# A change to a kernel

A Trainium2 kernel in raw Bass. Each change is traced through the code before it is run; then its result is given, and at the end why.

## The inputs

From the reference program:

~~~python
kernel_name = 'mk_xattn_ffn_d2_seqx_r4_af35d9'
~~~

The reference program's inputs, by name, type and shape:

~~~text
x: float32 [1, 2048, 256]
ctx_1024: float32 [1, 1601, 256]
mask_Bx1x1xS2_ff1: float32 [1, 1, 1, 1601]
mask_BxS2_bf0: bool [1, 1601]
L0_xattn_wq: float32 [256, 256]
L0_xattn_bq: float32 [256]
L0_xattn_wk: float32 [256, 256]
L0_xattn_bk: float32 [256]
L0_xattn_wv: float32 [256, 256]
L0_xattn_bv: float32 [256]
L0_xattn_wo: float32 [256, 256]
L0_xattn_bo: float32 [256]
L0_ffn_g_shared: float32 [256]
L0_ffn_W1_s: float32 [2, 256, 1024]
L0_ffn_b1_s: float32 [2, 1024]
L0_ffn_W2_s: float32 [2, 1024, 256]
L0_ffn_b2_s: float32 [2, 256]
L0_ffn_g_routed: float32 [256]
L0_ffn_W1_r: float32 [8, 256, 1024]
L0_ffn_b1_r: float32 [8, 1024]
L0_ffn_W2_r: float32 [8, 1024, 256]
L0_ffn_b2_r: float32 [8, 256]
L0_ffn_centroids: float32 [256, 8]
L1_xattn_Wq: float32 [256, 256]
L1_xattn_bq: float32 [256]
L1_xattn_Wk: float32 [256, 256]
L1_xattn_bk: float32 [256]
L1_xattn_Wv: float32 [256, 256]
L1_xattn_bv: float32 [256]
L1_xattn_Wo: float32 [256, 256]
L1_xattn_bo: float32 [256]
L1_ffn_theta: float32 [256, 256]
L1_ffn_phi: float32 [256, 256]
L1_ffn_theta_noise: float32 [256, 256]
L1_ffn_phi_noise: float32 [256, 256]
~~~

## The kernel

This version passes the check below. Parts that the changes do not touch are left out, as marked.

~~~python
import concourse.bass as bass
from concourse import mybir
from contextlib import ExitStack
F32 = mybir.dt.float32
BF16 = mybir.dt.bfloat16
F16 = mybir.dt.float16
U8 = mybir.dt.uint8
ALU = mybir.AluOpType
ACT = mybir.ActivationFunctionType
AX = mybir.AxisListType
P = 128
S = 2048
# ... lines 13 to 21 left out
NC = S // CH
TPC = CH // P
GROUP = 32
QH = P // GROUP
NQ = H // QH
# ... lines 27 to 31 left out
E_S, E_R = 2, 8
NE = E_S + E_R
HID = 1024
HT = HID // P
KCH = [(n, min(CH, KV - n)) for n in range(0, KV, CH)]
BCH = [(n, CH) for n in range(0, KV - CH, CH)] + [(KV - 66, 66)]
K_STACK = [0, 0, 1]
Q_STACK = [0, 1, 0]
SHIFT_ROW = HD * len(K_STACK)
MASK_ROW = SHIFT_ROW + PARTS
STACK = MASK_ROW + PARTS
WSCALE = 64.0
QSCALE = 4.0
FAR = 65504.0
MASKED = 4e9 / FAR
SAFE_SCORE = 68.0
LAMBDA = 3.0
PIECE = DH * HID // 2
HPIECE = PIECE // 2
EARLY = 2
PRE_LOADS = 16 * 6
AHEAD = 2
KEYS_AHEAD = 2
HB = 4
V_MORE = (0,)
V_LATE = 2
PROJECTION_AT = 226240
# ... lines 59 to 65 stand in the diff
T = 128
COPIED = (1, 2, 3, 5, 6, 7)
MAX_STEPS = 2 * S // T + E_R - 1
SLOTS = (MAX_STEPS + 3) * T
FILLS = 14
WARM = 24
LN_EPS = 1e-5
RMS_EPS = float(2.0 ** -23)
ROUND = 1.5 * 2.0 ** 23
PAIRS = 2 * (KT - 1) + 1
PACKED = PAIRS - 1
S_RING = 2
BANKS = 8
P_RING = 3
# ... lines 80 to 89 stand in the diff
def m_of(t):
    return KLAST if t == KT - 1 else P
def side_pieces(layer):
    order = []
    for c in range(NC + 1):
        done, ahead = c >= 1, c + 1 < NC
        turns = [("turn", c + 1, 0), ("turn", c + 1, 1)] if ahead else []
        outs = [("out", c - 1, 0), ("out", c - 1, 1)] if done else []
        asked = [("query", c + 1, 0), ("query", c + 1, 1)] if ahead else []
        back = [("xturn", c - 1, 0), ("xturn", c - 1, 1)] if done else []
# ... lines 100 to 112 stand in the diff
    for b in range(2):
        for j in range(QH):
            eng.dma_start(wo[GROUP * j + HD * b:GROUP * j + HD * (b + 1), :, :],
                          w.wo.rearrange("(i b j r) n -> b j r i n", i=DH, b=2, j=QH)[b, j]).then_inc(wo_loaded, 16)
    with nc.allow_non_contiguous_dma("a bias per row of values"):
        for b in range(2):
            for j in range(QH):
                eng.dma_start(bvp[GROUP * j + HD * b:GROUP * j + HD * (b + 1), :],
                              w.bv.rearrange("(i b j r) -> b j r i", i=DH, b=2, j=QH)[b, j]).then_inc(bv_loaded, 16)
def attention(nc, g, layer):
    w = g.attn[layer]
    first = layer == 0
    at = side_pieces(layer)
    with ExitStack() as es:
        sb = lambda name, shape, dt: es.enter_context(nc.sbuf_tensor(f"{name}_{layer}", shape, dt))
        sem = lambda name: nc.alloc_semaphore(name=f"{name}_{layer}")
        kraw = sb("kst", [P, H // 2, KV + 1], F32)
        kst = kraw[:].bitcast(F16)
        v = sb("v", [P, KT, NQ, QH, GROUP], F32)
        prob = sb("prob", [P, P_RING, QH, CH], F32)
        late_base = nc.sbuf_base
        late = sb("late", [P, 14 * CH], F32)
        xn = sb("xn", [P, TPC, D], F32)
        xpT = sb("xpT", [P, PARTS, DH, CH], F16)
        qraw = sb("qparts", [P, DH, PARTS, CH], F32)
        qparts = qraw[:].bitcast(F16)[:, :, :, 0:CH]
        scratch_base = nc.sbuf_base
        scratch = sb("scratch", [P, CH], F32)
        amat = nc.alloc_sbuf_tensor_at(f"amat_{layer}", [P, DH, P], F16, offset=scratch_base)
        maskparts = nc.alloc_sbuf_tensor_at(f"maskparts_{layer}", [KT, PARTS, P], F16, offset=scratch_base + DH * P * 4)
# ... lines 143 to 149 left out
        bqk = g.bqk[layer]
# ... lines 151 to 165 left out
        inverse = sb("inverse", [P, CH // GROUP], F32)
        lastexp = sb("lastexp", [P, CH // GROUP], F32)
        vlast = sb("vlast", [P, DH, 2], F32)
        if first:
            gains = sb("gains", [P, 2, DH], F32)
            centp = sb("centp", [P, DH, 2, 2 * E_R], F16)
            logit = sb("logit", [P, TPC, 2 * E_R], F32)
# ... lines 173 to 191 left out
        kparts = nc.alloc_sbuf_tensor_at(f"kparts_{layer}", [P, DH, PARTS, KV + 1], F16, offset=late_base)
        zrow = late[0:2 * PARTS * H, 13 * CH:14 * CH].bitcast(F16)[:, 0:CH]
        hpk = late[:, 0:2 * CH].rearrange("p (i s) -> p i s", i=2)
        osum = late[:, 2 * CH:3 * CH]
        spread = late[:, 3 * CH:4 * CH]
        square = [osum, spread]
        on = late[:, 4 * CH:6 * CH].rearrange("p (i d) -> p i d", d=D)
        if first:
            piece = [late[:, 6 * CH:7 * CH], late[:, 7 * CH:8 * CH], more[:, 0:CH]]
# ... lines 201 to 205 left out
        else:
# ... lines 207 to 209 left out
            back = g.ctxT[:].rearrange("p h k -> p (h k)")[:, 0:GATHERS * D].rearrange("p (n d) -> p n d", d=D)
# ... lines 211 to 226 left out
        mask_stored, shift_stored, b_loaded, q_stored = (sem(n) for n in ("mask_stored", "shift_stored", "b_loaded", "q_stored"))
# ... lines 228 to 239 left out
        last_projected, last_ready, last_exp, last_spread = (
            sem(n) for n in ("last_projected", "last_ready", "last_exp", "last_spread"))
# ... lines 242 to 244 left out
        side_done, side_free = sem("side_done"), sem("side_free")
# ... lines 246 to 268 left out
        m_gathered, m_mask, m_loaded, m_scored, m_topped, m_part, m_parts, m_stored, m_weight, m_step, m_kstored, m_qloaded = (
            sem(f"m_{n}") for n in ("gathered", "mask", "loaded", "scored", "topped", "part", "parts", "stored", "weight", "step", "kstored", "qloaded"))
        block = es.enter_context(nc.Block())
        keys = [("k", o, n) for o in range(DH) for n in range(len(KCH))]
        bounds = [("y", o, n) for o in range(DH) for n in range(len(BCH))]
        queries = [("q", o, 0) for o in range(DH)]
        jobs = keys + queries + bounds if first else keys + bounds + queries
        job = {name: n for n, name in enumerate(jobs)}
        done_before = 0 if first else KEYS_AHEAD
        highs = [j for j in jobs if j[0] != "y"]
        high = {name: n for n, name in enumerate(highs)}
        NCT = DH * len(KCH) if first else 0
        def safe_is_off(eng):
            eng.wait_ge(flag_step, 4)
            return eng.If(eng.value_load(g.safe[:], min_val=0, max_val=1) == 0)
        def lanes_of(a, s):
            return slice(HALF * a + s, HALF * a + SHIFT_ROW, len(K_STACK))
        def stack_rows(dram, part, quad, k0, k1):
            o, half = quad // 2, quad % 2
            rows = dram[part, o * P:(o + 1) * P, k0:k1]
            return rows.rearrange("(r t i a) k -> t a r i k", r=HD, t=2, a=2)[half]
        def unit_of(name, c, i):
            return {"out": NQ * (c + 1) + i, "turn": NQ * (c - 1) + (first or c == 1), "query": NQ * (c - 1) + (2 if c == 1 and not first else 1 + i + first),
                    "xturn": NQ * (c + 1) + 2,
                    "logit": NQ * (c + 1) + 3, "wave": NQ * (c + 1) + 2 + min(i, 1), "last": NQ * c + i}[name]
        def packed_half(j):
# ... lines 295 to 300 stand in the diff
            u = unit_of(name, c, i)
            return outp[(u + 1) % 2][:, at[name, c, i] % 2, :] if u < UNITS else tailbank[at[name, c, i] % len(tailbank)]
        def packed(c, i):
            return scratch[:] if i == 0 and c % 2 else hpk[:, i, :]
        def loads_of(u):
            b, n = u % Q_RING, u // Q_RING
            return Q_FIRST[b] + Q_LOADS * n if b < NQ else Q_LOADS * (n + 1)
        def sides_before(u):
            return sum(unit_of(*name) < u for name in at)
        def piece_of(k):
            e = (E_R, E_R + 1, *range(E_R))[k // 8]
            return e, k // 2 % 4, k % 2
        def stored_by(i, k):
            return 16 * len(range(i, k, C_RING))
        def beside(b):
            return v[:].rearrange("p t (i b) j n -> p t b i j n", b=2)[:, :, b, :, :, HD * (1 - b):HD * (2 - b)]
        def operands(c):
            return g.xhl[:, c] if c == NC - 1 else xhl
        def load_keys(eng, quad, groups):
            for s in groups:
                for jj in range(QH):
                    h = quad * QH + jj
                    o, j = divmod(h, BLOCK_HEADS)
                    eng.dma_start(kst[lanes_of(h % 2, s), h // 2, 0:KV],
                                  kparts[j:P:BLOCK_HEADS, o, K_STACK[s], 0:KV]).then_inc(k_loaded[quad], 16)
        def load_first_queries(eng, u, s, heads):
# ... lines 327 to 339 left out
        def _(sp):
# ... lines 341 to 343 left out
            def store_queries(c, parts):
                for o in parts:
                    sp.wait_ge(side_free, at["query", c, o] + 1)
# ... lines 347 to 361 left out
            def load_cut(k):
                e, q, half = piece_of(k)
                if q < DH:
                    src = g.w1_of(e)[q * P:(q + 1) * P, half * HPIECE:(half + 1) * HPIECE]
                    sp.dma_start(piece[k % C_RING], src).then_inc(piece_loaded[k % C_RING], 16)
                else:
                    r0 = (q - DH) * PIECE // 2 + half * HPIECE // 2
                    src = g.w2_of(e)[r0:r0 + HPIECE // 2, :]
                    sp.dma_start(piece[k % C_RING].rearrange("p (t n) -> p t n", n=D),
# ... lines 371 to 381 left out
            def store_operands(c):
                sp.wait_ge(side_free, at["xturn", c, 1] + 1)
# ... lines 384 to 420 left out
            sp.dma_start(g.mask_dram[0:PARTS, 0:three].rearrange("p (n k) -> p n k", k=CH),
                         ones.unsqueeze(1).broadcast_to([PARTS, KV // CH, CH])).then_inc(mask_stored, 16)
            sp.dma_start(g.mask_dram[0:PARTS, three:KV], ones[:, 0:KV - three]).then_inc(mask_stored, 16)
# ... lines 424 to 435 left out
            sp.dma_start(g.mask_dram[PARTS:2 * PARTS, 0:whole].rearrange("p (t k) -> t p k", k=P),
                         maskparts[0:KT - 1, :, :]).then_inc(mask_stored, 16)
            sp.dma_start(g.mask_dram[PARTS:2 * PARTS, whole:KV].unsqueeze(0),
                         maskparts[KT - 1:KT, :, 0:KLAST]).then_inc(mask_stored, 16)
            sp.wait_ge(k_split, len(KCH))
            load_keys(sp, 0, range(2))
            sp.wait_ge(mask_stored, 16 * 4)
# ... lines 443 to 558 left out
        def _(pool):
# ... lines 560 to 563 left out
            if first:
# ... lines 565 to 571 left out
                nc.gpsimd.affine_select(out=g.lane[:], in_=g.lane[:], compare_op=ALU.is_ge, fill=0.0, base=0,
                                        pattern=[[-GROUP, QH]], channel_multiplier=1).then_inc(sel_ready, 1)
                pool.wait_ge(sel_ready, 3)
                nc.gpsimd.affine_select(out=g.lane[:], in_=g.lane[:], compare_op=ALU.is_ge, fill=0.0, base=HD - 1,
                                        pattern=[[GROUP, QH]], channel_multiplier=-1).then_inc(sel_ready, 1)
# ... lines 577 to 590 left out
            def root_of_variance(c, ready, done):
                pool.wait_ge(ready, c + 1)
                nc.gpsimd.tensor_tensor(rstd[:], mv[:, :, 1], g.expo[:], ALU.pow).then_inc(done, 1)
# ... lines 594 to 651 left out
            with safe_is_off(pool):
                for c in range(1, NC):
                    if not first:
# ... lines 655 to 657 left out
                        for n in range(GATHERS):
                            gather(pool, back, c, n, m_gathered)
# ... lines 660 to 691 left out
        def _(act):
# ... lines 693 to 697 left out
            def scale_bias():
                loaded(wq_loaded, 32)
                nc.scalar.activation(bqrow[:, 1, :], bqrow[:, 0, :], ACT.Copy, scale=1.0 / LAMBDA).then_inc(brow_ready, 1)
# ... lines 701 to 704 left out
            def high_weights():
                loaded(wq_loaded, 32)
                nc.scalar.activation(wqp[:, 0], wq, ACT.Copy, scale=QSCALE).then_inc(wq_high, 1)
# ... lines 708 to 741 left out
            def table_of_exponentials():
                nc.scalar.activation(warm[0:1, 0:1], bqk[0:1, 0, 0:1], ACT.Exp, scale=0.0)
            if first:
# ... lines 745 to 747 left out
                for n in range(len(KCH)):
                    high_part("k", 1, n)
                act.wait_ge(v_cleared, 2)
                for o in range(DH):
                    high_part("q", o, 0)
                for t in range(V_MORE[layer], KT):
                    if t == KT - V_LATE:
                        table_of_exponentials()
                    values(t)
            else:
                for n in range(len(KCH)):
                    high_part("k", 1, n)
                act.wait_ge(k_split, len(KCH))
                load_keys(act, 0, range(2, len(K_STACK)))
                table_of_exponentials()
                act.wait_ge(v_cleared, 2)
                for t in range(V_BEFORE):
                    values(t)
                untangle_queries()
                for t in range(V_BEFORE, V_BETWEEN):
                    values(t)
                for o in range(DH):
                    high_part("q", o, 0)
                act.wait_ge(q_split, 1)
                for s in range(len(Q_STACK)):
                    load_first_queries(act, 0, s, range(2, QH))
                for t in range(V_BETWEEN, KT):
# ... lines 775 to 781 stand in the diff
                    G, t = u * PAIRS + n, u * KT + n // 2
                    act.wait_ge(scores_done, G + 1)
                    if n % 2 == 0 and t >= P_RING:
                        act.wait_ge(pv_done, t - P_RING + 1)
                    nc.scalar.activation(prob[:, t % P_RING, 2 * (n % 2):2 * (n % 2) + 2, :],
                                         score[G % S_RING], ACT.Exp, scale=0.25).then_inc(exp_done, 1)
                    if u and n == 0:
                        last_exponentials(u - 1)
            last_exponentials(UNITS - 1)
            if first:
                act.wait_ge(g.b1_loaded, 16)
                nc.scalar.activation(g.b1[0:1, 1, 0:1], g.b1[0:1, 0, 0:1], ACT.Gelu)
                for k in range(EARLY * HT):
                    act.wait_ge(early_hidden, k + 1)
                    if k >= HB:
                        act.wait_ge(early_split, k - HB + 1)
                    for dst in (g.hid[:, k % HB, :], g.hh[:, k // HT, k % HT, :]):
                        nc.scalar.activation(dst, banks[:, HB + k % HB, :], ACT.Gelu, bias=g.b1[:, 0, k % HT:k % HT + 1],
                                             scale=1.0 / WSCALE).then_inc(early_gelu, 1)
            if not first:
                def root(a, b):
                    act.wait_ge(power_ready, b)
                    nc.scalar.activation(power[:, a:b, :], power[:, a:b, :], ACT.Sqrt, scale=1.0 / WSCALE ** 2).then_inc(rooted, 1)
                c = NC - 1
                for n in range(c):
                    root(n * TPC, (n + 1) * TPC)
                for h in range(DH):
# ... lines 809 to 819 left out
        def _(dve):
# ... lines 821 to 844 left out
            def query_statistics(c):
                if first:
                    dve.wait_ge(x_loaded[c], 16)
                elif c:
# ... lines 849 to 884 left out
            def largest(o):
                dve.wait_ge(normed, len(BCH) * (o + 1))
                nc.vector.reduce_max(sizes[0:3 * GROUP, o:o + 1], nrm[0:3 * GROUP, 0:CH], AX.X).then_inc(sized, 1)
                nc.vector.reduce_max(sizes[3 * GROUP:P, o:o + 1], nrm[3 * GROUP:P, 0:BCH[-1][1]], AX.X).then_inc(sized, 1)
# ... lines 889 to 893 left out
            if first:
# ... lines 895 to 900 left out
                nc.vector.tensor_copy(g.headsel[:].rearrange("p (a j) -> p a j", j=BLOCK_HEADS), copies(GROUP // BLOCK_HEADS)).then_inc(heads_ready, 1)
# ... lines 902 to 986 left out
            with safe_is_off(dve):
                nc.vector.memset(g.marker[:], 0.0).then_inc(m_split, DH)
                for c in range(1, NC):
                    if first:
                        dve.wait_ge(x_loaded[c], 16)
                    else:
                        combine(c, back, m_gathered, GATHERS * c, m_added, GATHERS * (c - 1))
# ... lines 994 to 1016 left out
                    nc.vector.memset(g.weight[:, :, TPC:NT], 0.0).then_inc(m_weight, 1)
                    dve.wait_ge(m_weight, 1)
                nc.vector.memset(g.marker[:], 0.0).then_inc(m_topped, 2)
                dve.wait_ge(m_topped, 2)
                with dve.Fori(0, H) as h:
                    for t in range(NT):
                        dve.wait_ge(m_scored, h * NT + (t + 1))
                        nc.vector.reduce_max(top[:, 0, t:t + 1], slow_score[t % 2][:, 0:KV], AX.X).then_inc(m_topped, 1)
                    dve.wait_ge(m_topped, h * NT + (NT + 2))
                    nc.vector.tensor_scalar_mul(top[:, 1, :], top[:, 0, :], -1.0 / FAR).then_inc(m_part, 1)
                    dve.wait_ge(m_part, h * 2 + 1)
                    nc.vector.tensor_copy(topparts[:, 0, :], top[:, 1, :]).then_inc(m_part, 1)
                    dve.wait_ge(m_part, h * 2 + 2)
                    nc.vector.tensor_tensor(topparts[:, 1, :], top[:, 1, :], topparts[:, 0, :], ALU.subtract).then_inc(m_parts, 1)
                    dve.wait_ge(m_stored, h * (16 * PARTS) + 16 * PARTS)
            step = [0]
            def take(name, c, i):
                dve.wait_ge(side_done, at[name, c, i] + 1)
                return side_bank(name, c, i)
            def invert_sums(sums, into, b, signal, n):
                blocks = sums.shape[1] // GROUP
                by_query = into.rearrange("p (n r) -> p n r", r=GROUP)
                nc.vector.transpose(into, sums).then_inc(signal, 1)
                dve.wait_ge(signal, n + 1)
                nc.vector.reciprocal(inverse[:, 0:blocks], by_query[:, :, HD * (1 - b)]).then_inc(signal, 1)
                dve.wait_ge(signal, n + 2)
                nc.vector.transpose(into, inverse[:, 0:blocks].unsqueeze(2).broadcast_to([P, blocks, GROUP])).then_inc(signal, 1)
# ... lines 1044 to 1050 stand in the diff
                dve.wait_ge(last_spread, u + 1)
            def finish(u):
                c, q = u // NQ, u % NQ
                i, b = q // 2, q % 2
                spread_last(u)
                dve.wait_ge(pv_done, KT * (u + 1))
                nc.vector.scalar_tensor_tensor(osum, osum, vlast[:, i, b:b + 1], outp[u % 2][:, 0, :],
                                               ALU.mult, ALU.add).then_inc(half_read, 1)
                dve.wait_ge(half_read, u + 1)
                nc.vector.tensor_tensor(osum, osum, outp[u % 2][:, 1, :], ALU.add).then_inc(out_read, 1)
                dve.wait_ge(out_read, u + 1)
                invert_sums(osum, spread, b, chain_step, 4 * u)
                nc.vector.scalar_tensor_tensor(osum if b else packed(c, i), osum, g.lanes[:, b:b + 1], spread,
                                               ALU.mult, ALU.mult).then_inc(chain_step, 1)
                dve.wait_ge(chain_step, 4 * u + 4)
                if b:
                    if u == 1:
                        dve.wait_ge(bv_loaded, 16 * 2 * QH)
                    nc.vector.scalar_tensor_tensor(packed(c, i), packed(c, i), bvp[:, i:i + 1], osum, ALU.add, ALU.add).then_inc(hpk_done, 1)
                    dve.wait_ge(hpk_done, 2 * c + i + 1)
            def cut(k):
                e, q, _ = piece_of(k)
                i = k % C_RING
                scale = gains[:, e // E_R, q:q + 1] if q < DH else WSCALE
                dve.wait_ge(piece_loaded[i], 16 * (k // C_RING + 1))
                if k >= C_RING:
                    dve.wait_ge(piece_stored[i], 16 * (k // C_RING))
                nc.vector.tensor_scalar(halves[i][:, 0, :], piece[i], scale, None, ALU.mult).then_inc(high_done, 1)
                dve.wait_ge(high_done, k + 1)
                nc.vector.scalar_tensor_tensor(halves[i][:, 1, :], piece[i], scale, halves[i][:, 0, :],
# ... lines 1081 to 1085 left out
            def split_turned(bank, parts, h):
                step[0] += 1
                nc.vector.tensor_copy(parts[:, 0, h, :], bank).then_inc(evac_step, 1)
                dve.wait_ge(evac_step, step[0])
                nc.vector.tensor_tensor(parts[:, 1, h, :], bank, parts[:, 0, h, :], ALU.subtract).then_inc(side_free, 1)
# ... lines 1091 to 1098 left out
            def split_query(c, o):
                bank = take("query", c, o)
# ... lines 1101 to 1103 left out
                nc.vector.tensor_scalar(qparts[:, o, 0, :], bank, bqk[:, 0, o:o + 1], None, ALU.add).then_inc(evac_step, 1)
                dve.wait_ge(evac_step, step[0])
                nc.vector.scalar_tensor_tensor(qparts[:, o, 1, :], bank, bqk[:, 0, o:o + 1], qparts[:, o, 0, :],
                                               ALU.add, ALU.subtract).then_inc(side_free, 1)
            def add_projection(c, i):
                bank = take("out", c, i)
                t = c * TPC + 2 * i
                dve.wait_ge(bo_added, c + 1)
                nc.vector.tensor_tensor(g.x[:, t:t + 2, :], g.x[:, t:t + 2, :], bank.rearrange("p (t d) -> p t d", d=D),
                                        ALU.add).then_inc(side_free, 1)
                dve.wait_ge(side_free, at["out", c, i] + 1)
# ... lines 1115 to 1122 left out
            def out_normalise(c):
# ... lines 1124 to 1130 left out
                scale = oscale if first else orstd
                for i, t in enumerate(tiles):
                    nc.vector.tensor_scalar(on[:, i, :], g.x[:, t, :], omv[:, i, 0:1], scale[:, i:i + 1],
# ... lines 1134 to 1140 left out
            def take_turned(c, h):
                bank = take("xturn", c, h)
# ... lines 1143 to 1146 left out
                split_turned(bank, operands(c) if first else xpT, h)
            def take_logits(c):
                bank = take("logit", c, 0)
                sides = logit[:].rearrange("p t (a e) -> p t a e", a=2)
                tiles = g.gate[:, c * TPC:(c + 1) * TPC, :]
                nc.vector.tensor_copy(logit[:], bank[:, 0:TPC * 2 * E_R].rearrange("p (t e) -> p t e", t=TPC)).then_inc(side_free, 1)
                dve.wait_ge(side_free, at["logit", c, 0] + 1)
# ... lines 1154 to 1156 left out
            def take_wave(c, i):
                bank = take("wave", c, i)
# ... lines 1159 to 1162 left out
                nc.vector.tensor_copy(spread, bank).then_inc(evac_step, 1)
                dve.wait_ge(evac_step, step[0])
                nc.vector.tensor_tensor(spread, spread, bank, ALU.mult).then_inc(side_free, 1)
                dve.wait_ge(side_free, at["wave", c, i] + 1)
                nc.vector.tensor_tensor(power[:, n, :], spread[:, 0:D], spread[:, D:2 * D], ALU.add).then_inc(power_ready, 1)
                dve.wait_ge(power_ready, n + 1)
            def final(c):
                tiles = slice(c * TPC, (c + 1) * TPC)
                dve.wait_ge(rooted, c + 1)
                nc.vector.tensor_tensor(g.x[:, tiles, :], g.x[:, tiles, :], power[:, tiles, :], ALU.add).then_inc(final_done, 1)
            def claim_late():
                for quad in range(NQ):
                    dve.wait_ge(k_loaded[quad], 16 * K_LOADS)
                dve.wait_ge(mask_stored, 64)
                dve.wait_ge(shift_stored, 16)
            if first:
                dve.wait_ge(gain_loaded, 32)
                nc.vector.tensor_scalar_mul(gains[:], gains[:], WSCALE).then_inc(gain_ready, 1)
                dve.wait_ge(gain_ready, 1)
                dve.wait_ge(g.cent_loaded, 16)
                nc.vector.memset(centp[:], 0.0).then_inc(cent_step, 1)
                dve.wait_ge(cent_step, 1)
                nc.vector.tensor_scalar_mul(centp[:, :, 0, 0:E_R], g.cent[:], WSCALE).then_inc(cent_step, 1)
                nc.vector.tensor_scalar_mul(centp[:, :, 1, 0:E_R], g.cent[:], WSCALE).then_inc(cent_step, 1)
                dve.wait_ge(cent_step, 3)
                nc.vector.scalar_tensor_tensor(centp[:, :, 0, E_R:2 * E_R], g.cent[:], WSCALE, centp[:, :, 0, 0:E_R],
                                               ALU.mult, ALU.subtract).then_inc(cent_step, 1)
            for u in range(UNITS):
# ... lines 1191 to 1206 stand in the diff
                    if done:
                        add_projection(c - 1, 0)
                    cuts(u, 4, CUTS)
                if first and q == 1:
                    cuts(u, 0, 1)
                    if done:
                        add_projection(c - 1, 1)
                        out_moments(c - 1)
                    if ahead:
                        untangle(c + 1, 0)
                        cuts(u, 1, 2)
# ... lines 1218 to 1223 stand in the diff
                if first and q == 2:
                    if ahead:
                        split_query(c + 1, 0)
                    cuts(u, 0, 3)
# ... lines 1228 to 1233 stand in the diff
                        split_query(c + 1, 1)
                    cuts(u, 0, 3)
# ... lines 1236 to 1251 stand in the diff
                        add_projection(c - 1, 0)
                if not first and q == 1:
# ... lines 1254 to 1263 stand in the diff
                    if ahead and not done:
# ... lines 1265 to 1270 stand in the diff
                    if done:
                        take_turned(c - 1, 0)
                        take_turned(c - 1, 1)
                        take_wave(c - 1, 0)
                    if done and c + 2 < NC:
                        normalise(c + 2)
                if not first and q == 3:
# ... lines 1278 to 1283 stand in the diff
                done = 0
                for i in range(2):
                    cols = slice(i * D, (i + 1) * D)
                    nc.vector.scalar_tensor_tensor(osum[:, cols], osum[:, cols], vlast[:, 1, 1:2], outp[(UNITS - 1) % 2][:, 0, cols],
                                                   ALU.mult, ALU.add).then_inc(tail_step, 1)
                    dve.wait_ge(tail_step, done + 1)
                    nc.vector.tensor_tensor(osum[:, cols], osum[:, cols], outp[(UNITS - 1) % 2][:, 1, cols], ALU.add).then_inc(tail_step, 1)
                    dve.wait_ge(tail_step, done + 2)
                    done += 1
                    invert_sums(osum[:, cols], spread[:, cols], 1, tail_step, done + 1)
                    nc.vector.scalar_tensor_tensor(osum[:, cols], osum[:, cols], g.lanes[:, 1:2], spread[:, cols],
                                                   ALU.mult, ALU.mult).then_inc(tail_step, 1)
                    dve.wait_ge(tail_step, done + 5)
                    done += 5
                    nc.vector.scalar_tensor_tensor(hpk[:, 1, cols], hpk[:, 1, cols], bvp[:, 1:2], osum[:, cols], ALU.add, ALU.add).then_inc(hpk_done, 1)
            def last_waves():
                for i in range(TPC):
                    n = (NC - 1) * TPC + i
                    dve.wait_ge(squared, i + 1)
                    nc.vector.tensor_tensor(power[:, n, :], square[i % 2][:, 0:D], square[i % 2][:, D:2 * D], ALU.add).then_inc(power_ready, 1)
                    if i:
                        final_tile(i - 1)
                final_tile(TPC - 1)
            def final_tile(i):
                n = (NC - 1) * TPC + i
                dve.wait_ge(rooted, NC + i)
                nc.vector.tensor_tensor(g.x[:, n, :], g.x[:, n, :], power[:, n, :], ALU.add).then_inc(final_done, 1)
            def take_last_turned(h):
                dve.wait_ge(tail_high, h + 1)
                nc.vector.tensor_tensor(xpT[:, 1, h, :], side_bank("xturn", NC - 1, h), xpT[:, 0, h, :], ALU.subtract).then_inc(side_free, 1)
# ... lines 1314 to 1342 left out
        def _(pe):
# ... lines 1344 to 1360 left out
            def claim(name):
                n = job[name]
                if n >= 3:
# ... lines 1364 to 1366 left out
                    elif kind == "q":
# ... lines 1368 to 1371 left out
            def project_keys(o, n):
                n0, wd = KCH[n]
                bank = claim(("k", o, n))
                for c in range(DH):
                    last = nc.tensor.matmul(bank[:, 0:wd], wk[:, c, o * P:(o + 1) * P], g.ctxT[:, c, n0:n0 + wd],
                                            start=(c == 0), stop=(c == DH - 1))
                last.then_inc(projected, 1)
            def query_products(bank, o, halves_of):
                for c in halves_of:
                    for k, (a, b) in enumerate(PRODUCTS):
                        last = nc.tensor.matmul(bank, wqp[:, a, c, o * P:(o + 1) * P], xpT[:, b, c, :],
# ... lines 1383 to 1395 left out
            def bound(o, n):
                n0, wd = BCH[n]
                bank = claim(("y", o, n))
                nc.tensor.matmul(bank[:, 0:wd], amat[:, o, :], kparts[:, o, 0, n0:n0 + wd],
                                 start=True, stop=True).then_inc(projected, 1)
            def norm(i):
# ... lines 1402 to 1406 left out
                nc.tensor.matmul(nrm[GROUP * j:GROUP * (j + 1), 0:wd], g.headsel[:], product[:, i % 2, 0:wd],
                                 start=True, stop=True, tile_position=(0, GROUP * j)).then_inc(normed, 1)
# ... lines 1409 to 1438 left out
            def project_last_value():
                for i in range(DH):
                    for b in range(2):
                        for j in range(QH):
                            n0 = i * P + b * HALF + (j - b) * HD
                            for c in range(DH):
                                last = nc.tensor.matmul(lastp[GROUP * j:GROUP * (j + 1), i, b:b + 1], wv[:, c, n0:n0 + GROUP],
                                                        g.ctxT[:, c, KV - 1:KV], start=(c == 0), stop=(c == DH - 1),
                                                        tile_position=(0, GROUP * j))
                last.then_inc(last_projected, 1)
            def first_products():
# ... lines 1450 to 1458 left out
                rest = range(V_MORE[layer], KT - V_LATE)
# ... lines 1460 to 1528 left out
            def scores(G):
# ... lines 1530 to 1537 left out
                if n < PACKED:
                    for j in range(0, P, GROUP):
                        for a in range(2):
                            stack = slice(HALF * a, HALF * a + STACK)
                            last = nc.tensor.matmul(score[G % S_RING][j:j + GROUP, a, :], kst[stack, 2 * q + n % 2, t * P + j:t * P + j + GROUP],
                                                    qst[stack, u % Q_RING, n % 2, :], start=True, stop=True,
                                                    tile_position=(HALF * a, j))
                else:
                    for k in range(0, HALF, GROUP):
                        for j in range(QH):
                            a, i = j % 2, j // 2
                            stack, row = slice(HALF * a, HALF * a + STACK), HALF * packed_half(j) + k
                            last = nc.tensor.matmul(score[G % S_RING][row:row + GROUP, i, :], kst[stack, 2 * q + i, t * P + k:t * P + k + GROUP],
# ... lines 1551 to 1553 left out
            def last_scores(c, q):
                u = NQ * c + q
                bank = begin("last", c, q)
                for j in range(QH):
                    a, i = j % 2, j // 2
                    stack = slice(HALF * a, HALF * a + STACK)
                    last = nc.tensor.matmul(bank[GROUP * j:GROUP * (j + 1), :], kst[stack, 2 * q + i, KV - 1:KV].broadcast_to([STACK, GROUP]),
                                            qst[stack, u % Q_RING, i, :], start=True, stop=True, tile_position=(HALF * a, GROUP * j))
                last.then_inc(side_done, 1)
            def outputs(u, t):
                if t == 0:
                    if u >= 2:
                        pe.wait_ge(out_read, u - 1)
                    if sides_before(u):
                        pe.wait_ge(side_free, sides_before(u))
                pe.wait_ge(exp_done, exps_before(u, t) + (2 if t < KT - 1 else 1))
                for a in range(2):
                    rows = slice(HALF * a, HALF * (a + 1))
                    for j in range(QH):
                        if t == KT - 1 and a != packed_half(j):
                            continue
                        last = nc.tensor.matmul(outp[u % 2][GROUP * j:GROUP * (j + 1), a, :], v[rows, t, u % NQ, j, :],
                                                prob[rows, (u * KT + t) % P_RING, j if t < KT - 1 else j // 2, :],
                                                start=(t == 0), stop=(t == last_tile(a, j)),
                                                tile_position=(HALF * a, GROUP * j))
                last.then_inc(pv_done, 1)
            def begin(name, c, i):
                u, n = unit_of(name, c, i), at[name, c, i]
                if u < UNITS:
                    if u:
                        pe.wait_ge(out_read, u)
                    if n >= 2:
                        pe.wait_ge(side_free, n - 1)
                else:
                    pe.wait_ge(exp_done, UNITS * PAIRS)
                    pe.wait_ge(side_free, n - len(tailbank) + 1)
                return side_bank(name, c, i)
            def project_out(c, i, n, k):
# ... lines 1592 to 1596 left out
                bank = side_bank("out", c, i)
                tokens = slice((2 * i + n) * P, (2 * i + n + 1) * P)
                last = nc.tensor.matmul(bank[:, n * D:(n + 1) * D], packed(c, k)[:, tokens], wo[:, k, :], start=(k == 0), stop=(k == DH - 1))
                if n and k == DH - 1:
                    last.then_inc(side_done, 1)
            def turn_tokens(name, c, h, source):
                bank = begin(name, c, h)
                for i in range(TPC):
                    last = nc.tensor.transpose(bank[:, i * P:(i + 1) * P], source[:, i, h * P:(h + 1) * P], g.ident[:])
                last.then_inc(side_done, 1)
            def query(c, o, k):
                if k == 0:
                    begin("query", c, o)
                    pe.wait_ge(side_free, at["turn", c, 1] + 1)
# ... lines 1611 to 1613 left out
            def logits(c):
                bank = begin("logit", c, 0)
                pe.wait_ge(cent_step, 4)
                pe.wait_ge(side_free, at["xturn", c, 1] + 1)
                for i in range(TPC):
                    for h in range(DH):
                        for a in range(PARTS):
                            last = nc.tensor.matmul(bank[:, i * 2 * E_R:(i + 1) * 2 * E_R], operands(c)[:, a, h, i * P:(i + 1) * P], centp[:, h, a, :],
                                                    start=(h == 0 and a == 0), stop=(h == DH - 1 and a == PARTS - 1))
                last.then_inc(side_done, 1)
            def wave(c, i, h):
                if h == 0:
                    begin("wave", c, i)
                    pe.wait_ge(side_free, at["xturn", c, 1] + 1)
                for k, (a, b) in enumerate(PRODUCTS):
                    last = nc.tensor.matmul(side_bank("wave", c, i), xpT[:, b, h, i * P:(i + 1) * P], g.wave[:, a, h, :],
                                            start=(h == 0 and k == 0), stop=(h == DH - 1 and k == len(PRODUCTS) - 1))
                if h == DH - 1:
                    last.then_inc(side_done, 1)
            pe.wait_ge(shifts_loaded, 16 * 2 * NQ)
            def plan(c, q):
                ahead, done = c + 1 < NC, c >= 1
                turns = [("turn", c + 1, 0), ("turn", c + 1, 1)] if ahead else []
                outs = [("out", c - 1, i, n, k) for i in range(DH) for n in range(2) for k in range(DH)] if done else []
                asked = [("query", c + 1, o, k) for o in range(DH) for k in range(DH)] if ahead else []
                back = [("xturn", c - 1, 0), ("xturn", c - 1, 1)] if done else []
                waves = [("wave", c - 1, i, h) for i in range(TPC) for h in range(DH)] if done and not first else []
                logit = [("logit", c - 1)] if done and first else []
                if first:
                    pieces = (outs[0:4], outs[4:8] + turns, asked[0:2] + back, asked[2:4] + logit)[q]
                else:
                    pieces = (turns + outs[0:4], outs[4:8] + asked[0:2], asked[2:4] + back + waves[0:2], waves[2:8])[q]
                times = SIDES_AT[layer][q]
                if not first and not done:
# ... lines 1648 to 1654 stand in the diff
                if name == "turn":
                    if at_piece[0] == 0:
                        pe.wait_ge(xn_ready, TPC * (c + 1))
                    turn_tokens(name, c, at_piece[0], xn)
                if name == "out":
                    project_out(c, *at_piece)
                if name == "query":
                    query(c, *at_piece)
                if name == "xturn":
                    if at_piece[0] == 0:
                        pe.wait_ge(on_ready, TPC * (c + 1))
                    turn_tokens(name, c, at_piece[0], on)
                if name == "logit":
                    logits(c)
                if name == "wave":
                    wave(c, *at_piece)
            for G in range(S_RING):
                scores(G)
            pe.wait_ge(v_ready, KT)
            for u in range(UNITS):
                pieces = plan(u // NQ, u % NQ)
                for t in range(KT):
                    G = exps_before(u, t) + S_RING
                    if G < UNITS * PAIRS:
                        scores(G)
                    if u or t:
# ... lines 1681 to 1683 left out
                    if t in pieces:
                        side(*pieces[t])
            outputs(UNITS - 1, KT - 1)
            def hidden_ahead(a, b):
                for k in range(a, b if first else a):
                    if k == 0:
                        pe.wait_ge(exp_done, UNITS * PAIRS)
                        pe.wait_ge(side_free, sides_before(UNITS))
# ... lines 1692 to 1705 left out
            def output_ahead(i):
                pe.wait_ge(early_split, HT)
                pe.wait_ge(side_free, max(n + 1 for n in at.values() if n % len(tailbank) == i))
# ... lines 1709 to 1733 left out
def experts(nc, g):
# ... lines 1735 to 1744 left out
    with ExitStack() as es:
        sb = lambda name, shape, dt: es.enter_context(nc.sbuf_tensor(f"{name}_d", shape, dt))
        sem = lambda name: es.enter_context(nc.semaphore(f"{name}_d"))
# ... lines 1748 to 1751 left out
        turns = sb("turns", [P, DH, 2, D], F32)
        xs = sb("xs", [P, SUB, 2 * D], F16)
        before = sb("before", [P, (g.pre_at - nc.sbuf_base) // 4], F32)
# ... lines 1755 to 1876 left out
        def _(act):
            def gelu(b, i, h, k, width):
                act.wait_ge(hidden_done, k + 1)
                act.wait_ge(hid_free, k + 1)
                for dst in (hid[:, h % HB, 0:width], hh[:, i, h, 0:width]):
                    nc.scalar.activation(dst, hp[h % HB][:, 0:width], ACT.Gelu, bias=b1[:, b, h:h + 1],
                                         scale=1.0 / WSCALE).then_inc(gelu_done, 1)
            def step_gelu(b, h, k):
                act.wait_ge(hidden_done, k + 1)
                act.wait_ge(hid_free, k + 1)
                if h in COPIED:
                    nc.scalar.activation(hid[:, h % HB, 0:T], hp[h % HB][:, 0:T], ACT.Gelu, bias=b1[:, b, h:h + 1],
                                         scale=1.0 / WSCALE).then_inc(gelu_done, 2)
                else:
                    for dst in (hid[:, h % HB, 0:T], hh[:, 0, h, 0:T]):
                        nc.scalar.activation(dst, hp[h % HB][:, 0:T], ACT.Gelu, bias=b1[:, b, h:h + 1],
                                             scale=1.0 / WSCALE).then_inc(gelu_done, 1)
            nc.scalar.activation(g.gate[:], g.gate[:], ACT.Exp, scale=-1.0 / WSCALE).then_inc(exp_done, 1)
# ... lines 1895 to 1922 left out
        def _(dve):
            cosines = angle[:, :, 0, :]
            def whole_turns():
# ... lines 1926 to 1928 left out
                nc.vector.tensor_scalar(turns[:], angle[:], 1.0 / TWO_PI, ROUND, ALU.mult, ALU.add).then_inc(angle_step, 1)
                dve.wait_ge(angle_step, 2)
                nc.vector.tensor_scalar_sub(turns[:], turns[:], ROUND).then_inc(angle_step, 1)
            def less_turns(n, part):
                dve.wait_ge(angle_step, 3 + n)
                nc.vector.scalar_tensor_tensor(angle[:], turns[:], -part, angle[:], ALU.mult, ALU.add).then_inc(angle_step, 1)
# ... lines 1935 to 2057 left out
            waves = angle[:].rearrange("p c a n -> p c (a n)")
            dve.wait_ge(sines_ready, 1)
            nc.vector.tensor_scalar_mul(g.wave[:, 0], waves, WSCALE).then_inc(sines_split, 1)
            dve.wait_ge(sines_split, 1)
            nc.vector.scalar_tensor_tensor(g.wave[:, 1], waves, WSCALE, g.wave[:, 0], ALU.mult, ALU.subtract).then_inc(sines_split, 1)
# ... lines 2063 to 2164 left out
def program(nc, a, out):
# ... lines 2166 to 2170 left out
    for layer, names in enumerate((("wq", "wk", "wv", "wo"), ("Wq", "Wk", "Wv", "Wo"))):
        w = Core()
        w.wq, w.wk, w.wv, w.wo = (a[f"L{layer}_xattn_{n}"] for n in names)
        w.bq, w.bk, w.bv, w.bo = (a[f"L{layer}_xattn_{n}"] for n in ("bq", "bk", "bv", "bo"))
# ... lines 2175 to 2191 left out
    with ExitStack() as es:
# ... lines 2193 to 2200 left out
        g.headsel = sb("headsel", [P, GROUP], BF16)
        g.ownhead = sb("ownhead", [P, P], F32)
        g.expo = sb("expo", [P, TPC], F32)
        g.bqk = [sb(f"bqk{layer}", [P, 2, DH], F32) for layer in range(2)]
# ... lines 2205 to 2231 left out
        g.pre_at = nc.sbuf_base + (H // 2 * (KV + 1) + KT * NQ * QH * GROUP + KT * D) * 4
# ... lines 2233 to 2262 left out
~~~

## The check

Each version is built for the chip and then run in the instruction-level simulator with its race detector on. The run must end, and the outputs must be finite and agree with the reference within bounds. A version can fail by a data race, a semaphore race, a deadlock, NaN or inf, wrong values, a read of memory that it has not written, or a refusal by the build. The simulator fills memory that was never written with NaN and refuses most reads of bytes that still belong to an earlier tile.

## Change 1, to the kernel above

~~~diff
--- before.py
+++ after.py
@@ -59,7 +59,7 @@
 V_BEFORE = 7
 V_BETWEEN = 9
 CUTS = NE * 4 * 2
-CUTS_OF = [0, 7, 7, 5] + [5, 3, 6, 7] * (NC - 2) + [6, 4, 5, 4]
+CUTS_OF = [0, 5, 6, 6] + [5, 4, 6, 7] * (NC - 2) + [6, 4, 5, 4]
 FIRST_CUT = [sum(CUTS_OF[:u]) for u in range(UNITS + 1)]
 assert FIRST_CUT[-1] == CUTS
 C_RING = 3
@@ -80,10 +80,11 @@
 Q_RING = 5
 GATHERS = 2 * TPC
 FIRST_GATHERS = 2
-LAST_AT = 2
-SIDES_AT = [((6, 7, 9, 10), (3, 4, 6, 7, 9, 10), (3, 5, 7, 9), (4, 6, 8)),
-            ((3, 5, 7, 8, 10, 11), (3, 5, 6, 8, 10, 11), (3, 5, 7, 8, 10, 11), (3, 5, 6, 8, 9, 11))]
-LATE_AT = ((), (7, 9), (3, 5, 7, 9), ())
+LAST_AT = ((4, 11, 10, 8), (5, 8, 5, 11))
+FIRST_LAST_AT = ((8, 11, 10, 8), (5, 11, 10, 6))
+SIDES_AT = [((6, 7, 9, 10), (2, 3, 5, 6, 8, 9), (2, 4, 6, 8), (2, 4, 6)),
+            ((2, 4, 6, 7, 9, 10), (2, 4, 5, 7, 9, 10), (2, 4, 6, 8, 10, 11), (2, 4, 5, 7, 8, 10))]
+LATE_AT = ((), (7, 9), (2, 4, 6, 8), ())
 TWO_PI = 6.283185307179586
 class Core:
     pass
@@ -100,13 +101,13 @@
         lasts = [[("last", c, q)] if c < NC else [] for q in range(NQ)]
         waves = [("wave", c - 1, i) for i in range(TPC)] if done else []
         if layer == 0:
-            order += lasts[0] + outs[:1] + lasts[1] + outs[1:] + turns + lasts[2] + asked[:1] + back
-            order += lasts[3] + asked[1:] + ([("logit", c - 1, 0)] if done else [])
+            order += lasts[0] + outs + turns + lasts[1] + asked[:1] + back + lasts[2]
+            order += asked[1:] + ([("logit", c - 1, 0)] if done else []) + lasts[3]
         elif c == 0:
-            order += lasts[0] + lasts[1] + turns + lasts[2] + asked + lasts[3]
+            order += lasts[0] + turns + lasts[1] + asked + lasts[2] + lasts[3]
         else:
-            order += lasts[0] + turns + outs[:1] + lasts[1] + outs[1:] + asked[:1]
-            order += lasts[2] + asked[1:] + back + waves[:1] + lasts[3] + waves[1:]
+            order += turns + lasts[0] + outs + lasts[1] + asked[:1]
+            order += asked[1:] + lasts[2] + back + waves + lasts[3]
     return {name: n for n, name in enumerate(order)}
 def load_projection(nc, eng, w, wo, bo, bvp, wo_loaded, bo_loaded, bv_loaded):
     eng.dma_start(bo[:], w.bo.rearrange("(a n) -> a n", a=1).broadcast_to([P, D])).then_inc(bo_loaded, 16)
@@ -295,6 +296,8 @@
             return j % 2 if j < 2 else 1 - j % 2
         def last_tile(a, j):
             return KT - 1 if a == packed_half(j) else KT - 2
+        def turned_last(u):
+            return osum if u else scratch[:]
         def exps_before(u, t):
             return PAIRS * u + 2 * t
         def side_bank(name, c, i):
@@ -775,7 +778,7 @@
                     values(t)
             def last_exponentials(u):
                 act.wait_ge(side_free, at["last", u // NQ, u % NQ] + 1)
-                nc.scalar.activation(lastexp[:], osum.rearrange("p (n r) -> p n r", r=GROUP)[:, :, 0], ACT.Exp, scale=0.25).then_inc(last_exp, 1)
+                nc.scalar.activation(lastexp[:], turned_last(u).rearrange("p (n r) -> p n r", r=GROUP)[:, :, 0], ACT.Exp, scale=0.25).then_inc(last_exp, 1)
             act.wait_ge(v_ready, KT)
             for u in range(UNITS):
                 for n in range(PAIRS):
@@ -1044,7 +1047,9 @@
                 dve.wait_ge(signal, n + 3)
             def take_last(u):
                 bank = take("last", u // NQ, u % NQ)
-                nc.vector.transpose(osum, bank).then_inc(side_free, 1)
+                if u == 0:
+                    dve.wait_ge(mask_stored, 64)
+                nc.vector.transpose(turned_last(u), bank).then_inc(side_free, 1)
             def spread_last(u):
                 dve.wait_ge(last_exp, u + 1)
                 nc.vector.transpose(osum, lastexp[:].unsqueeze(2).broadcast_to([P, CH // GROUP, GROUP])).then_inc(last_spread, 1)
@@ -1191,16 +1196,17 @@
                 c, q = u // NQ, u % NQ
                 if u:
                     finish(u - 1)
-                    take_last(u)
                 ahead, done = c + 1 < NC, c >= 1
                 if first and q == 0:
                     if ahead:
                         query_statistics(c + 1)
                     if u == 0:
                         normalise(c + 1)
+                        take_last(u)
                         claim_late()
-                        take_last(0)
                     cuts(u, 0, 1)
+                    if u:
+                        take_last(u)
                     if ahead and u:
                         normalise(c + 1)
                     cuts(u, 1, 4)
@@ -1218,6 +1224,7 @@
                         untangle(c + 1, 1)
                     else:
                         cuts(u, 1, 2)
+                    take_last(u)
                     if done:
                         out_normalise(c - 1)
                     cuts(u, 2, CUTS)
@@ -1228,6 +1235,7 @@
                     if done:
                         take_turned(c - 1, 0)
                         take_turned(c - 1, 1)
+                    take_last(u)
                     cuts(u, 3, CUTS)
                 if first and q == 3:
                     if ahead:
@@ -1236,16 +1244,19 @@
                     if done:
                         take_logits(c - 1)
                         add_norm(c - 1)
+                    take_last(u)
                     cuts(u, 3, CUTS)
                 if not first and q == 0:
                     if u == 0:
+                        take_last(u)
                         query_statistics(c + 1)
                         normalise(c + 1)
                         claim_late()
-                        take_last(0)
                     if done and ahead:
                         untangle(c + 1, 0)
                         untangle(c + 1, 1)
+                    if u:
+                        take_last(u)
                     if done and c + 2 < NC:
                         query_statistics(c + 2)
                     if done:
@@ -1254,10 +1265,12 @@
                     if done:
                         add_projection(c - 1, 1)
                         out_moments(c - 1)
+                        take_last(u)
                         out_normalise(c - 1)
                     else:
                         untangle(c + 1, 0)
                         untangle(c + 1, 1)
+                        take_last(u)
                     if ahead and done:
                         split_query(c + 1, 0)
                 if not first and q == 2:
@@ -1265,6 +1278,7 @@
                         split_query(c + 1, 0)
                     if ahead:
                         split_query(c + 1, 1)
+                    take_last(u)
                     if not done:
                         query_statistics(c + 2)
                         normalise(c + 2)
@@ -1278,6 +1292,7 @@
                     if done:
                         for i in range(1, TPC):
                             take_wave(c - 1, i)
+                    take_last(u)
             def finish_halves():
                 spread_last(UNITS - 1)
                 dve.wait_ge(pv_done, KT * UNITS)
@@ -1648,7 +1663,7 @@
                     pieces, times = ([], turns, asked, [])[q], LATE_AT[q]
                 elif not done or q == 0:
                     times = times[len(times) - len(pieces):]
-                return {LAST_AT: ("last", c, q), **{t: piece for t, piece in zip(times, pieces)}}
+                return {(LAST_AT if done else FIRST_LAST_AT)[layer][q]: ("last", c, q), **{t: piece for t, piece in zip(times, pieces)}}
             def side(name, c, *at_piece):
                 if name == "last":
                     last_scores(c, *at_piece)
~~~

### Trace

1. The hunks, in order.
   - `CUTS_OF`: the number of weight cuts per unit.
   - `LAST_AT`, `FIRST_LAST_AT`, `SIDES_AT`, `LATE_AT`: the tile `t` at which PE issues each side piece.
   - `side_pieces`: the numbering `at`, which sets the bank half, the `side_done` wait and the `side_free` waits.
   - `turned_last`: unit 0 uses `scratch` instead of `osum`.
   - `last_exponentials`: ACT reads that buffer.
   - `take_last`: adds a `mask_stored` wait and a new destination.
   - DVE unit loop: `take_last(u)` moves to a separate place in each q.
   - `plan`: the new key for the "last" piece.

2. Do the cuts still add up? NC is 4, from S = 2048 and a CH of 512 (one fp32 bank). The sum is 17 + 2*22 + 19 = 80, and `CUTS` is 10*4*2 = 80. The assert holds.

3. Is `scratch` free when unit 0's transpose lands there? It overlays `amat` and `maskparts`.
   - The two `maskparts` DMAs and the two `ones` DMAs give 64 on `mask_stored`, and the new wait asks for 64.
   - The `amat` matmuls precede `last_scores` on PE. The Trainium skill's TensorE page says that matmuls complete in program order, so `side_done` covers them.
   - ACT reads after `side_free` reaches at["last",0,0]+1 = 1, because the piece is number 0 in both layers.
   - Could `normalise` or `query_statistics` overwrite it first? Their bodies are partly unseen. However, `packed(1, 0)` is also `scratch` and stays live from `finish(4)` until its projection in c=2, while layer 1 runs `normalise(3)` in unit 6. The buffer is therefore not a temporary of `normalise`, and likely not of `query_statistics` either.
   - `osum` is first written by `spread_last(0)` in `finish(0)`, after `claim_late()`. Closed.

4. Can later `take_last` calls clobber `osum`? `finish(u-1)` ends with a wait on `chain_step` or `hpk_done` after its last read of `osum`. `finish(u)` begins with `last_exp`. ACT waits for unit u-1's side piece after its first exponential of unit u, and DVE frees that piece inside unit u-1. No cycle forms there.

5. The numbering `at` must match both PE's issue order and DVE's take order, since `side_done` is one running count. Layer 0:
   - c=0: last0 at 8; turns at 8, 9 and last1 at 11; query 0 at 6, 8 and last2 at 10; query 1 at 4, 6 and last3 at 8. This matches `lasts[0]`, `turns`, `lasts[1]`, `asked[:1]`, `lasts[2]`, `asked[1:]`, `lasts[3]`.
   - c=1, 2: last0 at 4, out 0 at 6–10; out 1 at 2–6, turns at 8, 9, last1 at 11; query and back at 2–8, last2 at 10; query and logit at 2–6, last3 at 8. This matches.
   - c=3: back at 2, 4 with last2 at 10, and logit at 2 with last3 at 8. This matches, and DVE takes in the same order.

6. Layer 1, c=0: last0 at 5; turns at 7, 9 and last1 at 11; queries at 2–8 and last2 at 10; last3 at 6. This matches. For c=1, 2:
   - q0: turns at 2, 4, last at 5, out from 6.
   - q1: out at 2, 4, 5, 7, last at 8, query 0 at 9, 10.
   - q2: query 1 at 2, 4, last at 5, back at 6, 8, wave 0 at 10, 11.
   - q3: waves at 2–10, last at 11.
   All four match.

7. Layer 1, c=3, where `ahead` is false.
   - q0: four `outs`, right-aligned by `not done or q == 0` to 6, 7, 9, 10, with last at 5. Correct.
   - q1: out at 2, 4, 5, 7, last at 8. Correct.
   - q2: `asked[2:4] + back + waves[0:2]` shrinks to four pieces. The right-alignment does not apply, because c=3 is done and q is 2. `zip` gives xturn 0 at 2, xturn 1 at 4, and the two wave pieces at 6, 8. "last" sits at `LAST_AT[1][2]` = 5.
   PE therefore issues xturn 0, xturn 1, last. The numbering has `asked[1:] + lasts[2] + back`, so last comes before both.

8. The numbers: layer 1 has 8 pieces for c=0 and 16 each for c=1, 2, so c=3 starts at 40. last0 = 40, outs = 41, 42, last1 = 43, last2 = 44, xturn 0 = 45, xturn 1 = 46, waves from 47. In unit 14 the banks are `outp[1]`, half n % 2.
   - PE issues xturn 0 (45) once `side_free` >= 44. It writes half 1 and brings `side_done` to 45.
   - DVE `take_last(14)` waits for `side_done` >= 45. xturn 0 satisfies it, and DVE reads half 0, where nothing of unit 14 has been written. `side_free` becomes 45.
   - PE xturn 1 (46) waits for `side_free` >= 45, then writes half 0; `side_done` is 46. DVE takes xturn 0 from half 1 correctly.
   - PE last (44) waits only for `side_free` >= 43 and overwrites half 0, bringing `side_done` to 47. DVE takes xturn 1 on `side_done` >= 47 and gets the last-key scores.

9. Is this a race or a deadlock? The read of half 0 precedes xturn 1 through `side_free` 45. The overwrite follows xturn 1 on PE, and the later DVE read follows it through `side_done` 47. All increments of `side_done` come from PE in order, and every wait is met. The accesses are ordered but carry the wrong contents.

10. What does `take_last(14)` read? `outp[1]` half 0 was written by unit 13's outputs and read by `finish(13)`, so it is written memory.
    - Unit 13 has q=1, b=1. `invert_sums` takes its denominators at `HD * (1 - b)` = 0, so partition 0 of each group of 32 holds the sum of exponentials.
    - `last_exponentials` reads column 0 of each transposed block, which is exactly that partition, and applies `Exp` with scale 0.25.

11. How large is that sum? `BCH` and the half-filled last tile point to about 1600 keys, so about 800 per half. In the safe case `zrow` suggests a zero shift, though the lines that store it are left out. Terms near or above 1 then give a sum of several hundred. exp(0.25*800) exceeds fp32, and any sum above about 355 overflows.
    - `lastexp` becomes inf and `spread_last(14)` spreads it. `osum * vlast + outp` becomes inf, and the reciprocal becomes 0. The product inf * 0 is NaN in `packed(3, 1)`.
    - With shifted scores the sums could stay small, and the result would be finite but wrong.

12. Weighing: the order mismatch in layer 1, unit 14 is certain on every schedule, and nothing earlier fails. The stale read should overflow the exponential before any comparison of outputs. Inf or NaN is the forecast, with finite wrong values as the alternative if the inputs take the shifted path.

Verdict before the run: it produces NaN or inf (chance of passing: 3 in 100).

### Result

The version produced NaN or inf.

~~~text
NonfiniteError: dt.float32@late_1_set+1024:[[7168, 128], [32, 16]]_acted has 1342 nonfinite elements, 65.52734375%
~~~

## Trying a fix

Steps 7 to 11 found it: `late_1_set+1024` is layer 1's `osum`, `[32, 16]` the column that `last_exponentials` reads, and the 1342 nonfinite elements fit `Exp` over unit 13's stale sums. In layer 1, the shortened q = 2 list must start after "last" at 5; right-alignment supplies that.

~~~diff
--- before.py
+++ after.py
@@ -1662,5 +1662,5 @@
                 if not first and not done:
                     pieces, times = ([], turns, asked, [])[q], LATE_AT[q]
-                elif not done or q == 0:
+                elif not done or q == 0 or (q == 2 and not first):
                     times = times[len(times) - len(pieces):]
                 return {(LAST_AT if done else FIRST_LAST_AT)[layer][q]: ("last", c, q), **{t: piece for t, piece in zip(times, pieces)}}
~~~

In unit 14 of layer 1 the four pieces move to 6, 8, 10 and 11, behind last at 5, so PE issues numbers 44 to 47 in order. For c = 1, 2 six pieces fill six times and nothing moves; q = 1 keeps its left alignment, which its last at 8 needs. Unit 15 ends with last at 11, as numbered. The remaining risk is a fault in the tail that the early stop hid, or one resting on left-out lines. Chance of passing: 90 in 100.

The patched version passed the check.

The run confirms that starting the four pieces behind "last" at 5 closes the fault in the simulator; the patched version was not run on a chip. The patch cures the order and adds no wait. It gives up the early places of xturn 0, xturn 1 and the wave pieces, 2, 4, 6, 8, for this one unit. The printed lists show no other unit to mend. That unit 13's sums overflowed was inferred, not measured.

## Why change 1 failed

The deciding rule comes from the code: `side_done` is one running count, so PE's issue order must equal the order of `at`; a wait for a count cannot tell which piece raised it. Before the change, `LAST_AT = 2` preceded every side time, so "last" came first in each unit however `elif not done or q == 0:` aligned a shortened list.

A chip would be harmed too (not run): every wait is met, and half 0 does not hold the piece that DVE takes from it.

The trace in hindsight. The forecast was right, and by the real cause. Step 7 decided it, and step 8 followed the counts to the stale half; both hold. Step 11 rested on guesses: the key count of about 1600, the zero shift, and the size of the sum of exponentials. The result bears out its forecast of a nonfinite exponential, in 65.5 % of the elements, and rules out the finite alternative. The check stopped there, before the NaN that step 11 derived downstream. The patched version passed with the order of that one unit mended, so the mismatch is the fault.

To carry over. When side pieces are retimed against one running semaphore count, list the issue order for every chunk, the last included where lists shrink and `zip` shifts the remaining pieces earlier, and compare it with the numbering.
